# GNN layer with residual and layernorm: waits at the start of the vector engine's main phase, and a counter in the sync engine's loops of the general path

A Trainium2 kernel in raw Bass, reviewed for correctness before it was run.

## The reference

~~~python
import numpy as np
import jax
import jax.numpy as jnp
def _softmax(x, axis=-1):
    return jax.nn.softmax(x, axis=axis)
def _gelu(x):
    return jax.nn.gelu(x, approximate=True)
def _silu(x):
    return jax.nn.silu(x)
def _sigmoid(x):
    return jax.nn.sigmoid(x)
def _layernorm(x, axis=-1, eps=1e-05):
    m = jnp.mean(x, axis=axis, keepdims=True)
    v = jnp.var(x, axis=axis, keepdims=True)
    return (x - m) / jnp.sqrt(v + eps)
def _scatter_add(tgt, idx, src, axis=0):
    return tgt.at[idx].add(src)
def _segment_sum(src, seg, n):
    return jax.ops.segment_sum(src, seg, n)
kernel_name = 'mk_gnn_resnorm_d1_gnn_r32_1f46d2'
def setup_inputs(seed: int=0):
    np.random.seed(seed)
    _w = jnp.asarray
    def _rec_inputs():
        import jax
        import jax.numpy as jnp
        _gk = jax.random.key(seed)
        x = -0.0003713 + 1 * jax.random.normal(jax.random.fold_in(_gk, 1), (50000, 128), jnp.float32)
        _s = jax.random.randint(jax.random.fold_in(_gk, 2), (25000,), 0, 50000, jnp.int32)
        _d = jax.random.randint(jax.random.fold_in(_gk, 3), (25000,), 0, 50000, jnp.int32)
        _loop = jnp.arange(50000, dtype=jnp.int32)
        src = jnp.concatenate([_s, _d, _loop])
        dst = jnp.concatenate([_d, _s, _loop])
        _o = jnp.argsort(dst, stable=True)
        src = src[_o]
        dst = dst[_o]
        return (x, src, dst)
    x, src, dst = _rec_inputs()
    def _L0_gnn_setup():
        import jax, jax.numpy as jnp
        import numpy as np
        NUM_NODES = 3125
        NUM_EDGES = 50000
        IN_DIM = 128
        OUT_DIM = 128
        key = jax.random.key(seed)
        k_x, k_e, k_ws, k_bs, k_wn, k_bn = jax.random.split(key, 6)
        bound = 1.0 / np.sqrt(IN_DIM)
        return {'x': jax.random.normal(k_x, (NUM_NODES, IN_DIM), dtype=jnp.float32), 'W_self': jax.random.uniform(k_ws, (OUT_DIM, IN_DIM), jnp.float32, -bound, bound), 'b_self': jax.random.uniform(k_bs, (OUT_DIM,), jnp.float32, -bound, bound), 'W_neigh': jax.random.uniform(k_wn, (OUT_DIM, IN_DIM), jnp.float32, -bound, bound), 'b_neigh': jax.random.uniform(k_bn, (OUT_DIM,), jnp.float32, -bound, bound), 'edge_index': jax.random.randint(k_e, (2, NUM_EDGES), 0, NUM_NODES, dtype=jnp.int64)}
    _L0_gnn_all = _L0_gnn_setup()
    _L0_gnn_in = {k: v for k, v in _L0_gnn_all.items() if k in ('W_self', 'b_self', 'W_neigh', 'b_neigh')}
    del _L0_gnn_all
    return {'x': x, 'src': src, 'dst': dst, 'L0_gnn_W_self': _L0_gnn_in['W_self'], 'L0_gnn_b_self': _L0_gnn_in['b_self'], 'L0_gnn_W_neigh': _L0_gnn_in['W_neigh'], 'L0_gnn_b_neigh': _L0_gnn_in['b_neigh']}
def reference(x, src, dst, L0_gnn_W_self, L0_gnn_b_self, L0_gnn_W_neigh, L0_gnn_b_neigh):
    import jax
    import jax.numpy as jnp
    def _L0_gnn_ref(x, W_self, b_self, W_neigh, b_neigh, edge_index):
        import jax, jax.numpy as jnp
        import numpy as np
        NUM_NODES = 3125
        NUM_EDGES = 50000
        IN_DIM = 128
        OUT_DIM = 128
        h_self = x @ W_self.T + b_self
        src, dst = (edge_index[0], edge_index[1])
        messages = x[src] @ W_neigh.T + b_neigh
        h_neigh = jax.ops.segment_sum(messages, dst, num_segments=x.shape[0])
        return jax.nn.relu(h_self + h_neigh)
    edge_index = jnp.stack([src, dst])
    x = _layernorm(x + _L0_gnn_ref(x, L0_gnn_W_self, L0_gnn_b_self, L0_gnn_W_neigh, L0_gnn_b_neigh, edge_index), axis=-1)
    return x
_drawn_inputs = setup_inputs
def setup_inputs(seed=0):
    import zlib
    import numpy as np
    out = dict(_drawn_inputs(seed))
    spreads = {}
    factors = {}
    for name, (base, spread) in spreads.items():
        noise = np.random.default_rng([zlib.crc32(name.encode()), seed]).standard_normal(out[name].shape)
        drawn = base * np.exp(spread * noise) if base else spread * noise
        out[name] = jnp.asarray(drawn.astype(out[name].dtype))
    for name, factor in factors.items():
        out[name] = (out[name] * factor).astype(out[name].dtype)
    return out
~~~

## The kernel before

This version failed with a data race:

~~~text
RaceCondition: Single-core race (core 0)
READ(table_row) without proper synchronization with prior op WRITE(table_row) which is DVE instruction #117, but this READ is only synchronized with DVE instructions through #116.
Prior Instruction I-1583 : DVE TensorCopy wait:S[dve_order]>=65 out=[dt.int32@table_row_set+12:[[1703, 1], [13, 131]]] in=[dt.float32@trio_thirds_set:[[131, 1], [1, 131]]]  update:S[thirds_done]++1
Current Instruction I-1598 : DVE TensorLoad wait:S[bn_landed]>=16 out=[R[DVE_word1585], R[DVE_word1586], R[DVE_word1587], R[DVE_word1588], R[DVE_word1589], R[DVE_word1590], R[DVE_word1591], R[DVE_word1592], R[DVE_word1593], R[DVE_word1594], R[DVE_word1595], R[DVE_word1596], R[DVE_word1597]] in=[dt.int32@table_row_set:[[1703, 1], [1, 13]]] 
~~~

Parts that the change does not touch are left out, as marked.

~~~python
import numpy as np
import concourse.bass as bass
from concourse import mybir
from contextlib import ExitStack
FP32 = mybir.dt.float32
BF16 = mybir.dt.bfloat16
INT32 = mybir.dt.int32
ALU = mybir.AluOpType
ACT = mybir.ActivationFunctionType
AXIS_X = mybir.AxisListType.X
P = 128
NODES, DIM, EDGES = 50000, 128, 100000
EPS = 1e-5
EDGE_ROWS = 125
EDGE_COLS = EDGES // EDGE_ROWS
BLOCK = 200
BLOCKS = EDGES // BLOCK
BLOCKS_PER_ROW = EDGE_COLS // BLOCK
TILES = -(-NODES // P)
LAST_ROWS = NODES - (TILES - 1) * P
PACKED = EDGES - NODES
CHUNKS = -(-PACKED // P)
COLUMNS = 4
SPREAD = -(-(CHUNKS + 1) // COLUMNS)
ENTRIES = SPREAD * COLUMNS
WINDOW = 312
SHIFT_BITS = 8
HIGH_BITS = -(1 << 16)
PAD = 400
NO_NODE = 65535
SPAN = 3
DRIFT = 8
RING = 96
STAGE = 16
GATHER_SEMS = 12
ROW = DIM + 4
TABLE = SPAN + 1
TRIO = 3
TRIOS = -(-TILES // TRIO)
TRIO_TABLE = TRIO * TABLE + 1
DEEP = 4
UNROLL = 2 * DEEP
LOOPED = DEEP + ((CHUNKS - DRIFT - SPAN) // TRIO - 1 - DEEP) // UNROLL * UNROLL
GEN_EDGES = 125
GEN_STEPS = EDGES // GEN_EDGES
GEN_ROWS = 125
GEN_TILES = NODES // GEN_ROWS
ZERO_ROWS = 28
SUM_ROWS = 14 * P * ZERO_ROWS
def gnn_kernel(nc, x, src, dst, w_self, b_self, w_neigh, b_neigh, out):
    with ExitStack() as ctx:
        def sb(name, shape, dtype=FP32):
            return ctx.enter_context(nc.sbuf_tensor(name, shape, dtype))
        def sem(name):
            return ctx.enter_context(nc.semaphore(name))
# ... lines 56 to 97 left out
def build_common_case(nc, ctx, k, x, src, dst, out):
    def sb(name, shape, dtype=FP32):
        return ctx.enter_context(nc.sbuf_tensor(name, shape, dtype))
    def sem(name):
        return ctx.enter_context(nc.semaphore(name))
    def scratch(name, shape, dtype):
        return nc.dram_tensor(name, shape, dtype, kind="Internal").ap()
# ... lines 105 to 178 left out
    bank = [ctx.enter_context(nc.psum_tensor(f"bank{i}", [P, 512], FP32)) for i in range(8)]
# ... lines 180 to 198 left out
    table_landed = sem("table_landed")
    thirds_done = sem("thirds_done")
    words_done = sem("words_done")
    falls_found = sem("falls_found")
    fields_done = sem("fields_done")
    fields_turned = sem("fields_turned")
    chunks_known = sem("chunks_known")
    dve_order = sem("dve_order")
    checks_done = sem("checks_done")
# ... lines 208 to 244 left out
    with nc.Block() as block_:
# ... lines 246 to 310 left out
        def _(pool):
# ... lines 312 to 338 left out
            def gather(r, slot):
                round_ = slot // GATHER_SEMS
                if not (isinstance(r, int) and r == 0 and round_ == 0):
                    pool.wait_ge(gathered[slot % GATHER_SEMS], r * (16 * (RING // GATHER_SEMS)) + 16 * round_)
                    pool.sem_inc(slots_free, 1)
                nc.gpsimd.indirect_dma_start(ring[:, slot, 0:DIM], None, x,
                                             bass.IndirectOffsetOnAxis(ap=staged[:, slot:slot + 1], axis=0)
                                             ).then_inc(gathered[slot % GATHER_SEMS], 16)
            def stage(r, h, count):
# ... lines 348 to 352 left out
                for slot in range(h * STAGE, h * STAGE + count):
                    gather(r, slot)
            pool.wait_ge(chunks_known, 2)
            for h in range(RING // STAGE):
                stage(0, h, STAGE)
            pool.wait_ge(chunks_known, 4)
            with pool.Fori(1, CHUNKS // RING, 1) as r:
                for h in range(RING // STAGE):
# ... lines 361 to 363 left out
        def _(dve):
# ... lines 365 to 488 left out
            dve.wait_ge(fields_turned, 1)
            v.tensor_copy(chunk_src[:, 0:SPREAD], bank[0][:, 0:SPREAD]).then_inc(chunks_known, 1)
            v.tensor_copy(chunk_dst[:, 0:SPREAD], bank[0][:, SPREAD:2 * SPREAD]).then_inc(chunks_known, 1)
            dve.wait_ge(table_landed, 48)
            link(v.tensor_tensor(thirds[:, 0:TILES], bounds_row[:, 1:TILES + 1, 0], bounds_row[:, 0:TILES, 1], ALU.is_gt))
            link(v.reduce_sum(trio_thirds[:], thirds[:].rearrange("a (t q) -> a t q", q=TRIO), AXIS_X))
            v.tensor_copy(table_row[:, :, TRIO_TABLE - 1], trio_thirds[:]).then_inc(thirds_done, 1)
            def check():
                link(v.tensor_tensor(drift_out[:], drift[:], drift_in[:], ALU.not_equal))
                v.reduce_sum(checks[0:SPREAD, 2:3], drift_out[:], AXIS_X)
                link(v.scalar_tensor_tensor(cover[:], bounds_row[:, 0:TILES, 1], float(P * (SPAN - 2)), bounds_row[:, 1:TILES + 1, 0],
                                            ALU.add, ALU.is_lt))
                v.reduce_sum(check_all[:, 1:2], cover[:], AXIS_X)
                link(v.tensor_tensor(length[:], bounds_row[:, 1:CHUNKS + 1, 2], bounds_row[:, 0:CHUNKS, 2], ALU.subtract))
                link(v.tensor_scalar(too_long[:], length[:], float(WINDOW), None, ALU.is_gt))
                link(v.reduce_sum(check_all[:, 2:3], too_long[:], AXIS_X))
                v.tensor_copy(checks[0:1, 1:2], check_all[:, 1:2])
                v.tensor_copy(checks[0:1, 3:4], check_all[:, 2:3]).then_inc(checks_done, 1)
            def conclude():
                dve.wait_ge(checks_summed, 1)
                link(v.tensor_copy(check_sums[:], sum_bank[0][0:1, 0:6]))
                link(v.tensor_scalar(check_sums[:, 4:5], check_sums[:, 4:5], float(PACKED), None, ALU.not_equal))
                link(v.reduce_sum(check_all[:, 0:1], check_sums[:], AXIS_X))
                link(v.tensor_scalar(k.needs_general[:], check_all[:, 0:1], 0.0, None, ALU.is_gt))
            def load_words(t, u):
                return load_table(dve, t + u, tiles_of(t + u)[0])
            def pick_chunks(t, u, words, tiles, s0, s1):
                for q in tiles:
                    n = (t + u) * TRIO + q
                    first_chunk = dve.snap(words[q][SPAN], min_val=0, max_val=CHUNKS - 1)
                    ins = v.scalar_tensor_tensor(pick[u % 2][:, q, s0:s1, :], column3[:, s0:s1, :], tile_base[:, bass.ds(n, 1)],
                                                 chunk_dst[:, bass.ds(first_chunk + s0, s1 - s0)].unsqueeze(2).to_broadcast([P, s1 - s0, P]),
                                                 ALU.add, ALU.is_equal)
                return ins
            def pick_tile(t, u, words, q):
                tau = t + u
                if q == 0 and not (isinstance(tau, int) and tau < 2):
                    dve.wait_ge(tiles_summed, (tau - 1) * TRIO)
                if q < tiles_of(tau)[0] - 1:
                    pick_chunks(t, u, words, [q], 0, SPAN - 1)
            def last_picks(t, u, words):
                tiles = tiles_of(t + u)[0]
                with dve.If(dve.snap(words[TRIO][0], min_val=0, max_val=TRIO) > 0):
                    pick_chunks(t, u, words, range(tiles), SPAN - 1, SPAN)
                pick_chunks(t, u, words, range(tiles - 1, tiles), 0, SPAN - 1).then_inc(pick_built, 1)
                free_table(dve, words)
            def add_degrees(t, u):
                tau, b = t + u, u % 2
                tiles, rows = tiles_of(tau)
                dve.wait_ge(h_done, tau + 1)
                for q in range(tiles):
                    ins = v.scalar_tensor_tensor(with_degree[b][0:rows, q, :], k.bn[0:rows, :], sums[u % DEEP][0:rows, q, DIM:DIM + 1],
                                                 h_bank[b][0:rows, q * DIM:q * DIM + DIM], ALU.mult, ALU.add)
                ins.then_inc(h_used, 1)
            def residual(t, u):
                tau, b = t + u, u % 2
                tiles, rows = tiles_of(tau)
                dve.wait_ge(h_used, tau + 1)
                if not (isinstance(tau, int) and tau < DEEP):
                    dve.wait_ge(result_done, tau - (DEEP - 1))
                v.scalar_tensor_tensor(y[u % DEEP][0:rows, 0:tiles, :], with_degree[b][0:rows, 0:tiles, :], 0.0,
                                       x_in[u % DEEP][0:rows, 0:tiles, :], ALU.max, ALU.add).then_inc(y_done, 1)
            def statistics(t, u):
                tau, b = t + u, u % DEEP
                tiles, rows = tiles_of(tau)
                dve.wait_ge(y_done, tau + 1)
                for q in range(tiles):
                    ins = v.bn_stats(stats[b][0:rows, q, :], y[b][0:rows, q, :])
                ins.then_inc(stats_done, 1)
            def aggregate(t, u):
                tau, b = t + u, u % DEEP
                tiles, rows = tiles_of(tau)
                for q in range(tiles):
                    ins = v.bn_aggr(mean_var[b][0:rows, q, :], stats[b][0:rows, q, :])
                ins.then_inc(mean_var_done, 1)
            def invert(t, u):
                tau, b = t + u, u % DEEP
                tiles, rows = tiles_of(tau)
                if not (isinstance(tau, int) and tau + 1 >= TRIOS):
                    dve.wait_ge(stats_done, tau + 2)
                dve.wait_ge(std_done, tau + 1)
                v.reciprocal(rstd[b][0:rows, 0:tiles], std[b][0:rows, 0:tiles]).then_inc(rstd_done, 1)
            def scale_mean(t, u):
                tau, b = t + u, u % DEEP
                tiles, rows = tiles_of(tau)
                dve.wait_ge(rstd_done, tau + 1)
                v.scalar_tensor_tensor(minus_mean[b][0:rows, 0:tiles], mean_var[b][0:rows, 0:tiles, 0], -1.0,
                                       rstd[b][0:rows, 0:tiles], ALU.mult, ALU.mult).then_inc(norm_ready, 1)
            def step(t, u):
                tau = t + u
                known = isinstance(tau, int)
                picks = not known or tau + 2 < TRIOS
                rest = not known or 1 <= tau <= TRIOS
                scaling = not known or 2 <= tau < TRIOS + 2
                if rest:
                    add_degrees(t, u - 1)
                if picks:
                    words = load_words(t, u + 2)
                    pick_tile(t, u + 2, words, 0)
                if rest:
                    residual(t, u - 1)
                if picks:
                    pick_tile(t, u + 2, words, 1)
                if rest:
                    statistics(t, u - 1)
                if picks:
                    last_picks(t, u + 2, words)
                if known and tau == 1:
                    dve.wait_ge(stats_done, 1)
                if scaling:
                    invert(t, u - 2)
                if rest:
                    aggregate(t, u - 1)
                if scaling:
                    scale_mean(t, u - 2)
            dve.wait_ge(k.bn_landed, 16)
            for u in range(2):
                words = load_words(0, u)
                pick_tile(0, u, words, 0)
                pick_tile(0, u, words, 1)
                last_picks(0, u, words)
            pack_start(1, COLUMNS)
            for u in range(DEEP):
                pack_bits(1, COLUMNS, range(u * SHIFT_BITS // DEEP, (u + 1) * SHIFT_BITS // DEEP))
                if u == DEEP - 1:
                    pack_end(1, COLUMNS)
                step(0, u)
            check()
            dve.wait_ge(fields_turned, 2)
            v.tensor_copy(chunk_src[:, SPREAD:ENTRIES], bank[0][:, 0:ENTRIES - SPREAD]).then_inc(chunks_known, 1)
            v.tensor_copy(chunk_dst[:, SPREAD:ENTRIES], bank[1][:, 0:ENTRIES - SPREAD]).then_inc(chunks_known, 1)
            dve.wait_ge(chunks_known, 4)
            with dve.Fori(DEEP, LOOPED - UNROLL + 1, UNROLL) as t:
                for u in range(UNROLL):
                    step(t, u)
            for u in range(TRIOS + 2 - LOOPED):
                step(LOOPED, u)
            conclude()
        @block_.tensor
        def _(pe):
            mm = nc.tensor.matmul
            pe.wait_ge(k.consts_made, 1)
            pe.wait_ge(row_counts, 1)
            mm(bank[0][0:EDGE_ROWS, 0:1], k.before[0:EDGE_ROWS, 0:EDGE_ROWS], kept_upto[:, EDGE_COLS - 1:EDGE_COLS],
               start=True, stop=True).then_inc(rows_summed, 1)
            pe.wait_ge(k.consts_made, 2)
            for i, w in enumerate((k.ws, k.wn, k.wsum)):
                nc.tensor.transpose(bank[2 + i][:, 0:P], w[:], k.identity[:]).then_inc(k.weights_turned, 1)
            pe.wait_ge(fields_done, 1)
            nc.tensor.transpose(bank[0][:, 0:SPREAD], pair_value[:, 0, 0, :], k.identity[0:SPREAD, 0:SPREAD])
            nc.tensor.transpose(bank[0][:, SPREAD:2 * SPREAD], pair_value[:, 1, 0, :],
                                k.identity[0:SPREAD, 0:SPREAD]).then_inc(fields_turned, 1)
            def turn_x(t, u):
                tau, b = t + u, u % 2
                tiles, rows = tiles_of(tau)
                pe.wait_ge(x_landed[u % DEEP], 4 * (t + u // DEEP * DEEP) + 16)
                if not (isinstance(tau, int) and tau < 2):
                    pe.wait_ge(xt_copied, tau - 1)
                for q in range(tiles):
                    ins = nc.tensor.transpose(xt_bank[b][:, q * P:q * P + rows], x_in[u % DEEP][0:rows, q, :], k.identity[0:rows, 0:rows])
                ins.then_inc(xt_turned, 1)
            def sum_rows(t, u):
                tau, b = t + u, u % 2
                known = isinstance(tau, int)
                pe.wait_ge(pick_built, tau + 1)
                if not known or tau >= 2:
                    pe.wait_ge(sums_copied, tau - 1)
                tiles, _ = tiles_of(tau)
                words = load_table(pe, tau, tiles)
                def chunk_product(q, s):
                    slot = pe.snap(words[q][s], min_val=0, max_val=(RING - 1) * ROW)
                    return mm(sum_bank[b][:, q * ROW:q * ROW + DIM + 1], pick[b][:, q, s, :],
                              ring[:].rearrange("p c w -> p (c w)")[:, bass.ds(slot, DIM + 1)],
                              start=(q == 0 and s == 0), stop=(q == tiles - 1 and s == 1))
                for q in range(tiles):
                    ahead = u * TRIO + q + DRIFT + SPAN - 1
                    n = tau * TRIO + q
                    if known and tau == 0 and q == 0:
                        for c in range(ahead):
                            pe.wait_ge(gathered[c % GATHER_SEMS], 16)
                    if not known or n + DRIFT + SPAN - 1 < CHUNKS:
                        pe.wait_ge(gathered[ahead % GATHER_SEMS], 4 * t + 16 * (ahead // GATHER_SEMS + 1))
                    chunk_product(q, 0)
                with pe.If(pe.snap(words[TRIO][0], min_val=0, max_val=TRIO) > 0):
                    for q in range(tiles):
                        chunk_product(q, 2)
                for q in range(tiles):
                    chunk_product(q, 1).then_inc(tiles_summed, 1)
                free_table(pe, words)
            def turn_sums(t, u):
                tau, b = t + u, u % 2
                pe.wait_ge(sums_copied, tau + 1)
                if not (isinstance(tau, int) and tau < 2):
                    pe.wait_ge(st_copied, tau - 1)
                for q in range(tiles_of(tau)[0]):
                    ins = nc.tensor.transpose(st_bank[b][:, q * P:q * P + P], sums[u % DEEP][:, q, 0:DIM], k.identity[:])
                ins.then_inc(st_turned, 1)
            def products(t, u):
                tau, b = t + u, u % 2
                tiles, rows = tiles_of(tau)
                pe.wait_ge(st_copied, tau + 1)
                pe.wait_ge(xt_copied, tau + 1)
                if not (isinstance(tau, int) and tau < 2):
                    pe.wait_ge(h_used, tau - 1)
                for q in range(tiles):
                    h = h_bank[b][0:rows, q * DIM:q * DIM + DIM]
                    mm(h, k.ones_bf[0:3, 0:rows], k.bsn3[:], start=True, stop=False)
                    mm(h, x_t[b][:, q, 0:rows], k.wsum_t[:], start=False, stop=False)
                    ins = mm(h, sums_t[b][:, q, 0:rows], k.wn_t[:], start=False, stop=True)
                ins.then_inc(h_done, 1)
            def step(t, u):
                tau = t + u
                known = isinstance(tau, int)
                turn_sums(t, u)
                if not known or tau + 1 < TRIOS:
                    sum_rows(t, u + 1)
                    turn_x(t, u + 1)
                products(t, u)
            pe.wait_ge(k.weights_copied, 3)
            pe.wait_ge(k.parts_landed, 16)
            pe.wait_ge(table_landed, 48)
            pe.wait_ge(thirds_done, 1)
            pe.wait_ge(ones_set, 1)
            turn_x(0, 0)
# ... lines 713 to 721 left out
            ins.then_inc(fields_turned, 1)
            pe.wait_ge(chunks_known, 4)
            with pe.Fori(DEEP, LOOPED - UNROLL + 1, UNROLL) as t:
                for u in range(UNROLL):
# ... lines 726 to 737 left out
                tau, b = t + u, u % 2
                tiles, _ = tiles_of(tau)
                act.wait_ge(tiles_summed, tau * TRIO + tiles)
                nc.scalar.copy(sums[u % DEEP][:, 0:tiles, 0:DIM + 1],
                               sum_bank[b][:, 0:TRIO * ROW].rearrange("p (q w) -> p q w", q=TRIO)[:, 0:tiles, 0:DIM + 1]
                               ).then_inc(sums_copied, 1)
            def copy_sums_t(t, u):
                tau, b = t + u, u % 2
                tiles, _ = tiles_of(tau)
                act.wait_ge(st_turned, tau + 1)
                nc.scalar.copy(sums_t[b][:, 0:tiles, :], st_bank[b][:, 0:tiles * P].rearrange("p (q w) -> p q w", q=tiles)
                               ).then_inc(st_copied, 1)
            def copy_x_t(t, u):
                tau, b = t + u, u % 2
                tiles, rows = tiles_of(tau)
                act.wait_ge(xt_turned, tau + 1)
                nc.scalar.copy(x_t[b][:, 0:tiles, 0:rows],
                               xt_bank[b][:, 0:tiles * P].rearrange("p (q w) -> p q w", q=tiles)[:, :, 0:rows]
                               ).then_inc(xt_copied, 1)
            def deviation(t, u):
                tau, b = t + u, u % DEEP
                tiles, rows = tiles_of(tau)
                act.wait_ge(mean_var_done, tau + 1)
                nc.scalar.activation(std[b][0:rows, 0:tiles], mean_var[b][0:rows, 0:tiles, 1], ACT.Sqrt,
                                     bias=k.eps[0:rows, 0:1], scale=1.0).then_inc(std_done, 1)
            def normalise(t, u):
                tau, b = t + u, u % DEEP
                tiles, rows = tiles_of(tau)
                act.wait_ge(norm_ready, tau + 1)
                if not (isinstance(tau, int) and tau < DEEP):
                    act.wait_ge(stored[b], 4 * (t + u // DEEP * DEEP))
                for q in range(tiles):
                    ins = nc.scalar.activation(result[b][0:rows, q, :], y[b][0:rows, q, :], ACT.Identity,
                                               bias=minus_mean[b][0:rows, q:q + 1], scale=rstd[b][0:rows, q:q + 1])
                ins.then_inc(result_done, 1)
            def step(t, u):
                tau = t + u
                known = isinstance(tau, int)
                if not known or tau < TRIOS:
                    copy_sums_t(t, u)
                if not known or 2 <= tau < TRIOS + 2:
                    deviation(t, u - 2)
                if not known or tau >= 3:
                    normalise(t, u - 3)
                if not known or tau + 1 < TRIOS:
                    copy_sums(t, u + 1)
                    copy_x_t(t, u + 1)
            copy_x_t(0, 0)
            copy_sums(0, 0)
            for u in range(DEEP):
                step(0, u)
            with act.Fori(DEEP, LOOPED - UNROLL + 1, UNROLL) as t:
                for u in range(UNROLL):
                    step(t, u)
            for u in range(TRIOS + 3 - LOOPED):
                step(LOOPED, u)
def build_general_case(nc, ctx, k, x, src, dst, out):
    def sb(name, shape, dtype=FP32):
        return ctx.enter_context(nc.sbuf_tensor(name, shape, dtype))
    def sem(name):
        return ctx.enter_context(nc.semaphore(name))
    sums_dram = nc.dram_tensor("sums_dram", (SUM_ROWS, ROW), FP32, kind="Internal").ap()
    zero_rows = sb("zero_rows", [P, ZERO_ROWS * ROW])
    bs = sb("bs", [P, DIM])
    dst_line = sb("dst_line", [GEN_EDGES, GEN_EDGES], INT32)
    dst_own = sb("dst_own", [GEN_EDGES, 1], INT32)
    src_own = sb("src_own", [GEN_EDGES, 1], INT32)
    dst_value = sb("dst_value", [GEN_EDGES, 1])
    spare_row = sb("spare_row", [GEN_EDGES, 1])
    earlier = sb("earlier", [GEN_EDGES, GEN_EDGES])
    same = sb("same", [GEN_EDGES, GEN_EDGES])
    same_earlier = sb("same_earlier", [GEN_EDGES, GEN_EDGES])
    repeats = sb("repeats", [GEN_EDGES, 1])
    is_repeat = sb("is_repeat", [GEN_EDGES, 1])
    to_spare = sb("to_spare", [GEN_EDGES, 1])
    moved = sb("moved", [GEN_EDGES, 1])
    target = sb("target", [GEN_EDGES, 1], INT32)
    rows = sb("rows", [GEN_EDGES, ROW])
    totals = sb("totals", [GEN_EDGES, ROW])
    x_rows = sb("x_rows", [GEN_ROWS, DIM])
    sum_rows = sb("sum_rows", [GEN_ROWS, ROW])
    x_turned = sb("x_turned", [P, 2, GEN_ROWS])
    biased = sb("biased", [GEN_ROWS, DIM])
    before_relu = sb("before_relu", [GEN_ROWS, DIM])
    y = sb("gen_y", [GEN_ROWS, DIM])
    stats = sb("gen_stats", [GEN_ROWS, 6])
    mean_var = sb("gen_mean_var", [GEN_ROWS, 2])
    std = sb("gen_std", [GEN_ROWS, 1])
    rstd = sb("gen_rstd", [GEN_ROWS, 1])
    result = sb("gen_result", [GEN_ROWS, DIM])
    totals_bank = ctx.enter_context(nc.psum_tensor("totals_bank", [P, 512], FP32))
    turn_bank = ctx.enter_context(nc.psum_tensor("turn_bank", [P, 512], FP32))
    h_bank = ctx.enter_context(nc.psum_tensor("gen_h_bank", [P, 512], FP32))
    zeros_set = sem("gen_zeros_set")
    zeroed = sem("gen_zeroed")
    bs_landed = sem("gen_bs_landed")
    step_landed = sem("gen_step_landed")
    rows_wanted = sem("gen_rows_wanted")
    rows_landed = sem("gen_rows_landed")
    same_done = sem("gen_same_done")
    target_done = sem("gen_target_done")
    totals_done = sem("gen_totals_done")
    totals_copied = sem("gen_totals_copied")
    adds_wanted = sem("gen_adds_wanted")
    added = sem("gen_added")
    order = sem("gen_order")
    tile_landed = sem("gen_tile_landed")
    turned = sem("gen_turned")
    turned_copied = sem("gen_turned_copied")
    h_done = sem("gen_h_done")
    var_done = sem("gen_var_done")
    std_done = sem("gen_std_done")
    result_done = sem("gen_result_done")
    stored = sem("gen_stored")
    EDGE_LINKS = 9
    TILE_LINKS = 5
    def only_if_needed(engine, program):
        needed = engine.value_load(k.needs_general[0:1, 0:1], min_val=0, max_val=1)
        with engine.If(needed > 0):
            program(engine)
            engine.nop()
        with engine.Else():
            engine.nop()
        engine.nop()
    with nc.Block() as block:
        @block.sync
        def _(sp):
            def program(sp):
                sp.dma_start(bs[:], k.inputs[1].rearrange("(a d) -> a d", a=1).partition_broadcast(P)).then_inc(bs_landed, 16)
                sp.wait_ge(zeros_set, 1)
                zero_view = sums_dram.rearrange("(z p r) w -> z p (r w)", p=P, r=ZERO_ROWS)
                for z in range(SUM_ROWS // (P * ZERO_ROWS)):
                    sp.dma_start(zero_view[z, :, :], zero_rows[:]).then_inc(zeroed, 16)
                with sp.Fori(0, GEN_STEPS, 1) as s:
                    edges = bass.ds(s * GEN_EDGES, GEN_EDGES)
                    sp.dma_start(dst_line[:], dst[edges].rearrange("(a e) -> a e", a=1).partition_broadcast(GEN_EDGES)).then_inc(step_landed, 16)
                    sp.dma_start(dst_own[:], dst[edges].rearrange("(e a) -> e a", a=1)).then_inc(step_landed, 16)
                    sp.dma_start(src_own[:], src[edges].rearrange("(e a) -> e a", a=1)).then_inc(step_landed, 16)
                    sp.wait_ge(added, s * 16 + 16)
                with sp.Fori(0, GEN_TILES, 1) as n:
                    nodes = bass.ds(n * GEN_ROWS, GEN_ROWS)
                    sp.dma_start(x_rows[:], x[nodes, :]).then_inc(tile_landed, 16)
                    sp.dma_start(sum_rows[:], sums_dram[nodes, :]).then_inc(tile_landed, 16)
                    sp.wait_ge(result_done, n + 1)
            only_if_needed(sp, program)
        @block.gpsimd
        def _(pool):
            def program(pool):
                pool.wait_ge(zeroed, 16 * (SUM_ROWS // (P * ZERO_ROWS)))
                with pool.Fori(0, GEN_STEPS, 1) as s:
                    pool.wait_ge(step_landed, s * 48 + 48)
                    pool.sem_inc(rows_wanted, 1)
                    nc.gpsimd.indirect_dma_start(rows[:, 0:DIM], None, x,
                                                 bass.IndirectOffsetOnAxis(ap=src_own[:, 0:1], axis=0)).then_inc(rows_landed, 16)
                    pool.wait_ge(target_done, s + 1)
                    pool.wait_ge(totals_copied, s + 1)
                    pool.sem_inc(adds_wanted, 1)
                    nc.gpsimd.indirect_dma_start(sums_dram, bass.IndirectOffsetOnAxis(ap=target[:, 0:1], axis=0), totals[:], None,
                                                 compute_op=ALU.add).then_inc(added, 16)
            only_if_needed(pool, program)
        @block.vector
        def _(dve):
            def program(dve):
                v = nc.vector
                v.memset(zero_rows[:], 0.0).then_inc(zeros_set, 1)
                v.memset(rows[:, DIM:DIM + 1], 1.0)
                v.memset(rows[:, DIM + 1:ROW], 0.0)
                v.tensor_scalar(spare_row[:], k.partition[0:GEN_EDGES, :], float(NODES), None, ALU.add)
                v.tensor_scalar(earlier[:], k.column[0:GEN_EDGES, 0:GEN_EDGES], k.partition[0:GEN_EDGES, 0:1], None, ALU.is_lt).then_inc(zeros_set, 1)
                dve.wait_ge(zeros_set, 2)
                with dve.Fori(0, GEN_STEPS, 1) as s:
                    links = [0]
                    def link(ins):
                        links[0] += 1
                        ins.then_inc(order, 1)
                        dve.wait_ge(order, s * EDGE_LINKS + links[0])
                    dve.wait_ge(step_landed, s * 48 + 48)
                    link(v.tensor_copy(dst_value[:], dst_own[:]))
                    v.tensor_scalar(same[:], dst_line[:], dst_value[:, 0:1], None, ALU.is_equal).then_inc(same_done, 1)
                    dve.wait_ge(same_done, s + 1)
                    link(v.tensor_tensor(same_earlier[:], same[:], earlier[:], ALU.mult))
                    link(v.reduce_sum(repeats[:], same_earlier[:], AXIS_X))
                    link(v.tensor_scalar(is_repeat[:], repeats[:], 0.0, None, ALU.is_gt))
                    link(v.tensor_tensor(to_spare[:], spare_row[:], dst_value[:], ALU.subtract))
                    link(v.tensor_tensor(moved[:], to_spare[:], is_repeat[:], ALU.mult))
                    link(v.tensor_tensor(moved[:], moved[:], dst_value[:], ALU.add))
                    v.tensor_copy(target[:], moved[:]).then_inc(target_done, 1)
                    dve.wait_ge(target_done, s + 1)
                    dve.wait_ge(totals_done, s + 1)
                    link(v.tensor_copy(totals[:, 0:DIM], totals_bank[0:GEN_EDGES, 0:DIM]))
                    link(v.tensor_copy(totals[:, DIM:ROW], totals_bank[0:GEN_EDGES, DIM:ROW]))
                    dve.sem_inc(totals_copied, 1)
                dve.wait_ge(bs_landed, 16)
                with dve.Fori(0, GEN_TILES, 1) as n:
                    links = [0]
                    def link(ins):
                        links[0] += 1
                        ins.then_inc(order, 1)
                        dve.wait_ge(order, n * TILE_LINKS + (GEN_STEPS * EDGE_LINKS + links[0]))
                    dve.wait_ge(h_done, n + 1)
                    link(v.tensor_tensor(biased[:], bs[0:GEN_ROWS, :], h_bank[0:GEN_ROWS, 0:DIM], ALU.add))
                    link(v.scalar_tensor_tensor(before_relu[:], k.bn[0:GEN_ROWS, :], sum_rows[:, DIM:DIM + 1], biased[:], ALU.mult, ALU.add))
                    link(v.scalar_tensor_tensor(y[:], before_relu[:], 0.0, x_rows[:], ALU.max, ALU.add))
                    link(v.bn_stats(stats[:], y[:]))
                    dve.sem_inc(zeros_set, 1)
                    v.bn_aggr(mean_var[:], stats[:]).then_inc(var_done, 1)
                    dve.wait_ge(std_done, n + 1)
                    link(v.reciprocal(rstd[:], std[:]))
                    v.tensor_scalar(result[:], y[:], mean_var[:, 0:1], rstd[:, 0:1], ALU.subtract, ALU.mult).then_inc(result_done, 1)
                    dve.wait_ge(stored, n * 16 + 16)
            only_if_needed(dve, program)
        @block.tensor
        def _(pe):
            def program(pe):
                mm = nc.tensor.matmul
                pe.wait_ge(zeros_set, 2)
                with pe.Fori(0, GEN_STEPS, 1) as s:
                    pe.wait_ge(same_done, s + 1)
                    pe.wait_ge(rows_landed, s * 16 + 16)
                    mm(totals_bank[0:GEN_EDGES, 0:ROW], same[:], rows[:], start=True, stop=True).then_inc(totals_done, 1)
                with pe.Fori(0, GEN_TILES, 1) as n:
                    pe.wait_ge(tile_landed, n * 32 + 32)
                    nc.tensor.transpose(turn_bank[:, 0:GEN_ROWS], x_rows[:], k.identity[0:GEN_ROWS, 0:GEN_ROWS])
                    nc.tensor.transpose(turn_bank[:, GEN_ROWS:2 * GEN_ROWS], sum_rows[:, 0:DIM],
                                        k.identity[0:GEN_ROWS, 0:GEN_ROWS]).then_inc(turned, 1)
                    pe.wait_ge(turned_copied, n + 1)
                    mm(h_bank[0:GEN_ROWS, 0:DIM], x_turned[:, 0, :], k.ws_t[:], start=True, stop=False)
                    mm(h_bank[0:GEN_ROWS, 0:DIM], x_turned[:, 1, :], k.wn_t[:], start=False, stop=True).then_inc(h_done, 1)
            only_if_needed(pe, program)
        @block.scalar
        def _(act):
            def program(act):
                with act.Fori(0, GEN_TILES, 1) as n:
                    act.wait_ge(turned, n + 1)
                    nc.scalar.copy(x_turned[:], turn_bank[:, 0:2 * GEN_ROWS].rearrange("p (a r) -> p a r", a=2)).then_inc(turned_copied, 1)
                    act.wait_ge(var_done, n + 1)
                    nc.scalar.activation(std[:], mean_var[:, 1:2], ACT.Sqrt, bias=k.eps[0:GEN_ROWS, 0:1], scale=1.0).then_inc(std_done, 1)
                    act.wait_ge(result_done, n + 1)
                    act.dma_start(out[bass.ds(n * GEN_ROWS, GEN_ROWS), :], result[:]).then_inc(stored, 16)
                act.wait_ge(stored, GEN_TILES * 16)
            only_if_needed(act, program)
INPUTS = ["x", "src", "dst", "L0_gnn_W_self", "L0_gnn_b_self", "L0_gnn_W_neigh", "L0_gnn_b_neigh"]
def kernel(**inputs):
    import concourse.bacc as bacc
    from concourse.bass_utils import run_bass_kernel_spmd
    nc = bacc.Bacc("TRN2", target_bir_lowering=False, num_devices=1)
    arrays, args = {}, []
    for name in INPUTS:
        a = np.ascontiguousarray(inputs[name])
        arrays[f"in_{name}"] = a
        args.append(nc.dram_tensor(f"in_{name}", a.shape, mybir.dt.from_np(a.dtype), kind="ExternalInput").ap())
    out = nc.dram_tensor("out", (NODES, DIM), FP32, kind="ExternalOutput").ap()
# ... lines 990 to 993 left out
~~~

## The change

The vector engine builds the per-trio "third chunk" column of `table_row` and the first part of `chunk_dst`, then loads table words into registers and builds selection matrices. The change makes it wait for its own `thirds_done` and `chunks_known` increments before the first table load and the first pick. In the general path, the sync engine now increments `steps_ended` after the wait that closes each loop trip, so that the wait is followed by an instruction of that trip.

~~~diff
--- before.py
+++ after.py
@@ -601,8 +601,10 @@
                     aggregate(t, u - 1)
                 if scaling:
                     scale_mean(t, u - 2)
             dve.wait_ge(k.bn_landed, 16)
+            dve.wait_ge(thirds_done, 1)
+            dve.wait_ge(chunks_known, 2)
             for u in range(2):
                 words = load_words(0, u)
                 pick_tile(0, u, words, 0)
                 pick_tile(0, u, words, 1)
@@ -839,8 +841,9 @@
     totals_done = sem("gen_totals_done")
     totals_copied = sem("gen_totals_copied")
     adds_wanted = sem("gen_adds_wanted")
     added = sem("gen_added")
+    steps_ended = sem("gen_steps_ended")
     order = sem("gen_order")
     tile_landed = sem("gen_tile_landed")
     turned = sem("gen_turned")
     turned_copied = sem("gen_turned_copied")
@@ -873,13 +876,15 @@
                     sp.dma_start(dst_line[:], dst[edges].rearrange("(a e) -> a e", a=1).partition_broadcast(GEN_EDGES)).then_inc(step_landed, 16)
                     sp.dma_start(dst_own[:], dst[edges].rearrange("(e a) -> e a", a=1)).then_inc(step_landed, 16)
                     sp.dma_start(src_own[:], src[edges].rearrange("(e a) -> e a", a=1)).then_inc(step_landed, 16)
                     sp.wait_ge(added, s * 16 + 16)
+                    sp.sem_inc(steps_ended, 1)
                 with sp.Fori(0, GEN_TILES, 1) as n:
                     nodes = bass.ds(n * GEN_ROWS, GEN_ROWS)
                     sp.dma_start(x_rows[:], x[nodes, :]).then_inc(tile_landed, 16)
                     sp.dma_start(sum_rows[:], sums_dram[nodes, :]).then_inc(tile_landed, 16)
                     sp.wait_ge(result_done, n + 1)
+                    sp.sem_inc(steps_ended, 1)
             only_if_needed(sp, program)
         @block.gpsimd
         def _(pool):
             def program(pool):
~~~

## The check

The check is the build for the chip, then a run in the instruction-level simulator with its race detector on. The run must end, and the outputs must be finite and agree with the reference within bounds. The ways it can end:

A. it passes
B. a data race: two accesses to the same memory (SBUF, PSUM or DRAM) that nothing orders, a PSUM bank conflict among them
C. a semaphore race: a wait that different increments can meet, or an increment or clear that is not ordered with a wait and can change what the wait sees
D. deadlock or hang: instructions wait on each other for ever, whether the build finds the cycle, the simulator stops, or the run times out
E. NaN or inf turns up in an output or on the way
F. wrong values: finite, but they differ from the reference by more than the check allows
G. a read of memory that was never written or still holds another tile's data, or an access out of bounds
H. the build refuses the kernel: no space, an operand or instruction that the hardware rules do not allow, or a check of the builder such as low-precision accumulation
I. the chip stops the program with an error

## The review, before the run

**The reported race.** The writer is `v.tensor_copy(table_row[:, :, TRIO_TABLE - 1], trio_thirds[:]).then_inc(thirds_done, 1)`, DVE #117. The reader is the register load in `load_words(0, u)`, also on DVE. It was ordered only through #116, by the last `link`. Page "VectorE: DVE Perf Modes" of the Trainium skill says program order alone does not make a same-engine read-after-write safe. `dve.wait_ge(thirds_done, 1)` now covers #117 exactly, and later loads in the loops inherit it. The DMA part of `table_row` is covered by `dve.wait_ge(table_landed, 48)`.

**The second wait.** `chunk_dst[:, 0:SPREAD]` carries the second `chunks_known` increment and is issued before #117, so `chunks_known >= 2` is redundant but harmless. Both semaphores are raised by earlier DVE instructions that depend on nothing later, so neither wait can deadlock. All four `chunks_known` increments come from DVE in order.

**PE side of the table.** `pe.wait_ge(table_landed, 48)` and `pe.wait_ge(thirds_done, 1)` precede `sum_rows`. The second also orders DVE's reads of `bank[0]` before PE's later writes.

**DVE chain after the new waits.**
- `with_degree`: `residual` waits `h_used >= tau+1`. Safe.
- `y`: `statistics` waits `y_done`. Reuse four trios later waits `result_done >= tau-3`. Safe.
- `stats` to `bn_aggr`: `invert(t, u-2)` waits `stats_done` up to the current trio. Step 1 has its own wait, and at step TRIOS the wait is still present. Safe.
- `mean_var`, `rstd`, `minus_mean`: ordered through `std_done`, `rstd_done`, `norm_ready` and `result_done`. Safe.
- `pick`: two buffers; `tiles_summed >= (tau-1)*3` frees the one used at tau-2. The `s == 2` product precedes the counted `s == 1` product on PE. Safe.
- `check()` and `conclude()` link each dependent pair, or have a later link covering it.

**Counts.** TILES = 391, TRIOS = 131, CHUNKS = 391, ENTRIES = 392, LOOPED = 124. The loop runs t = 4, 12, …, 116. Since 3t is a multiple of 12, `4 * t + 16 * (ahead // GATHER_SEMS + 1)` is the right gather count. In the loop the furthest chunk is 374 + 10 = 384; the tail guards `< CHUNKS`. `stored[b]` at t = 12, u = -3 (trio 9) requires 32, which is two earlier stores. The prologue needs chunks only through 27 or so, inside the first 96 gathers, so Pool's wait for `chunks_known >= 4` closes no cycle.

**PSUM.** `sum_rows` starts once per bank (`q == 0 and s == 0`) and uses disjoint columns. By the Trainium skill's "PSUM — Partial Sum Buffer", the other tiles' first products overwrite, because the start cleared the bank's bits. The two-buffer banks are freed by `sums_copied`, `st_copied`, `xt_copied` and `h_used` at tau-1.

**Uninitialised reads.** The third slice of `pick` is written and read under the same table condition. PE reads 129 columns of a ring row: the gathered 128 plus the ones column guarded by `ones_set`.

**General path.** `steps_ended` is raised only by SP, at most 1200 times, and nobody waits on it. With these inputs each node has its loop edge and PACKED = 50000 other edges, so `needs_general` should be 0 and this path is skipped. One extra semaphore should not exhaust the 256 on the core, of which some are reserved.

**Least trust.** The second packing pass (`pack_start(1, COLUMNS)` through `pack_end`) is interleaved with the prologue steps, and the second field transposes reuse `bank[0]` and `bank[1]`. Their bodies are not shown. They run after the point where the earlier run stopped, so a missing same-engine wait or a bank still being read would appear there first. The visible `pe.wait_ge(chunks_known, 4)` closes the exit from that reuse, but its entry cannot be checked. Pool's ring refill inside `stage` is hidden too.

A 0.62, B 0.20, C 0.03, D 0.04, E 0.02, F 0.04, G 0.02, H 0.02, I 0.01

Forecast: A

## The result

The version passed the check.

## Why

**The table column.** The earlier run decides this place. It reported "READ(table_row) without proper synchronization with prior op WRITE(table_row) which is DVE instruction #117, but this READ is only synchronized with DVE instructions through #116." The write is `v.tensor_copy(table_row[:, :, TRIO_TABLE - 1], trio_thirds[:]).then_inc(thirds_done, 1)`. The read is the load of 13 words for the first trio, which in that run carried only `wait:S[bn_landed]>=16`.

The new `dve.wait_ge(thirds_done, 1)` waits on the increment of #117 itself and stands before the first `load_words(0, u)`. Later DVE loads follow the same wait. PE already had its own `pe.wait_ge(thirds_done, 1)`.

Three slips would have undone it:
- A wait placed after the first `load_words` would leave that load racing.
- The increment placed on the `reduce_sum` would leave the copy uncovered.
- A value of 2 would hang, since one increment is printed.

**The chunk columns.** `dve.wait_ge(chunks_known, 2)` needs the two copies into columns 0 to 97, which DVE issues before #117. The old report already counted DVE as synchronised through #116, so this wait looks redundant. A value of 3 would have hung: DVE would wait here for an increment that stands later in its own program, after `check()`.

**The pick buffers.** Two buffers serve all trios. Before trio tau is built, `dve.wait_ge(tiles_summed, (tau - 1) * TRIO)` requires all tiles of trios 0 to tau-2, and trio tau-2 is the last user of that buffer. PE raises the count on the `s == 1` product, the last one of each tile. For trio 2 a bound of one less would let DVE overwrite a matrix that PE still reads; from trio 3 on, the `h_done` wait at the head of the same step already lies behind those products in PE's order.

**Three sums in one bank.** `sum_rows` interleaves three groups: all `s == 0` products, then `s == 2`, then `s == 1`. It sets `start=(q == 0 and s == 0)`, so the bank's bits are cleared once, and the other tiles' first products overwrite in their own columns (3 × 132 = 396 of 512). With `start=(s == 0)` the second tile's start would clear the first tile's bits, and its later product would replace the sum. On a chip that would give wrong values, with no race. In `products` each group ends before the next starts, so a start per tile is right there.

**Statistics.** `invert(t, u - 2)` waits for `stats_done` at its own trio plus 2, which is the count that the current step's `statistics` reaches. Step 1 has no `invert`, hence `dve.wait_ge(stats_done, 1)`. Without that line the first `bn_aggr` would follow `bn_stats` with no wait between them.

**Prologue and cycles.** Pool waits for `chunks_known >= 4` only after staging 96 chunks. The prologue picks reach tile 17, and even the products of that tile need gathers only through chunk 27, so Pool's wait does not keep DVE from its third and fourth increment.

**What stays open.** `steps_ended` is raised at most 800 + 400 times and no printed line waits on it. It puts an SP instruction after the wait that closes each trip. The earlier run lacked this line and the `chunks_known` wait, but it stopped at the `table_row` race, so no run settles whether either was needed. If `needs_general` was 0, the general loops were built but not executed; the printed result does not say. The hidden packing, staging and store code is covered only by the pass.

## On a chip

Nothing shown is a run on a chip. Page "VectorE: DVE Perf Modes" of the Trainium skill reports stale same-engine reads on trn2 without a semaphore, which supports the new wait on `thirds_done`, though its cases are operands of engine instructions and not a register load. The general path, if these inputs skip it, would be untried on a chip as well.

## The review in hindsight

The forecast was right. The deciding step was matching the wait to the reported instruction: "`dve.wait_ge(thirds_done, 1)` now covers #117 exactly, and later loads in the loops inherit it." The review then worked the loop bounds, buffer reuse and gather counts through with numbers instead of stopping at the repaired line.

One step was thinner than it reads. "With these inputs each node has its loop edge and PACKED = 50000 other edges, so `needs_general` should be 0" rests on only one of the conditions. `conclude()` sums all of `check_sums`, and `check()` also feeds in the drift, `cover` and `too_long` tests. Whether those come out as zero for these random edges was assumed. The review also counted the `steps_ended` increments without asking what the instruction after the closing wait is for.

The place it trusted least, the second packing pass with the reuse of `bank[0]` and `bank[1]`, held in the run. Its lines are left out, so the 0.20 on a further race was a fair reserve after a run that had stopped early.

## What to carry to other kernels

When a race report names the last instruction that a read is ordered through, look for a wait that covers the writer it names and any later writer of that memory before the read, and check that the wait stands before the first read. A read on the same engine as its writer needs that wait, or an explicit drain, too. When groups in disjoint columns of one PSUM bank and the same quadrants are interleaved, check that only the first matmul issued there clears the bits. After a fix, count the later phases again, since the earlier run stopped before them.
